# A change to a kernel

A Trainium2 kernel in Tile for eight cores. Each change is traced through the code before it is run; then its result is given, and at the end why.

## The inputs

From the reference program:

~~~python
kernel_name = 'mk_vit_tower_d1_tok_img512_r4_f4bdf6'
~~~

The reference program's inputs, by name, type and shape, before any split over the cores:

~~~text
x: bfloat16 [128, 3, 196, 196]
L0_tok_W: bfloat16 [128, 588]
L0_tok_b: bfloat16 [128]
L0_tok_token: bfloat16 [1, 128]
L0_tok_pos: bfloat16 [197, 128]
L0_attn_lambda_real: bfloat16 [128]
L0_attn_lambda_imag: bfloat16 [128]
L0_attn_B: bfloat16 [128, 128, 2]
L0_attn_C: bfloat16 [128, 128, 2]
L0_attn_D: bfloat16 [128]
L0_attn_log_step: bfloat16 [128, 1]
L0_ffn_w_gating: bfloat16 [128, 6]
L0_ffn_gamma: bfloat16 [128]
L0_ffn_w1: bfloat16 [6, 128, 512]
L0_ffn_w2: bfloat16 [6, 512, 128]
~~~

## The kernel

This version passes the check below. Parts that the changes do not touch are left out, as marked.

~~~python
import math
from concourse import bass, mybir
from concourse.replica_groups import get_cc_xor_peer_info
F32 = mybir.dt.float32
BF16 = mybir.dt.bfloat16
I32 = mybir.dt.int32
ALU = mybir.AluOpType
ACT = mybir.ActivationFunctionType
AX = mybir.AxisListType
ENG = mybir.EngineType
T = 7
R = 28
NG = 4
CH = 4 * R
E = 6
FR = 3
NB = 12
LN_EPS = 1e-5
def input_shard_spec():
    return {"x": (("core_a", "core_b", "hbm"), None, None, None)}
def kernel(tc, ins, outs):
    nc = tc.nc
    out = outs[0]
    V, S, PE, G, SP = nc.vector, nc.scalar, nc.tensor, nc.gpsimd, nc.sync
    x = ins["x"]
    with (
# ... lines 27 to 30 left out
        tc.tile_pool(name="dram", bufs=1, space=bass.MemoryType.DRAM) as dp,
# ... lines 32 to 35 left out
    ):
        with tc.manual_schedule():
            colb = cp.tile([128, 8], BF16, name="colb")
            def pcolumn(eng, k, ap):
                eng.dma_start(out=colb[:, k:k + 1], in_=ap)
            def one_d(n):
                return ins[n].rearrange("(p o) -> p o", o=1)
            def iota_i(shape, pattern, base, mult, name):
                ti = cp.tile(shape, I32, name=name + "i")
                G.iota(ti[:], pattern, base=base, channel_multiplier=mult)
                return ti
            def iota_f(shape, pattern, base, mult, name):
                ti = iota_i(shape, pattern, base, mult, name)
                tf = cp.tile(shape, F32, name=name)
                V.tensor_copy(tf[:], ti[:])
                return tf
            NA = T + 1
            NT = NA + R + 1
            warm = cp.tile([128, 1], F32, name="warm")
            V.memset(warm[:], 0.0)
            S.activation(warm[:], warm[:], ACT.Exp)
            pcolumn(SP, 3, ins["L0_attn_log_step"][:, :])
            pcolumn(SP, 1, one_d("L0_attn_lambda_real"))
            pcolumn(SP, 2, one_d("L0_attn_lambda_imag"))
            wsb = cp.tile([128, 588], BF16, name="wsb")
            S.dma_start(out=wsb[:], in_=ins["L0_tok_W"][:, :])
            dif = iota_f([128, 128], [[1, 128]], 0, -1, "dif")
            idx = iota_f([128, NT], [[1, NT]], 0, 0, "idx")
            bsb = cp.tile([128, 128, 2], BF16, name="bsb")
            G.dma_start(out=bsb[:], in_=ins["L0_attn_B"][:, :, :])
            csb = cp.tile([128, 128, 2], BF16, name="csb")
            G.dma_start(out=csb[:], in_=ins["L0_attn_C"][:, :, :])
            possb = cp.tile([98, 2, 128], BF16, name="possb")
            G.dma_start(out=possb[:], in_=ins["L0_tok_pos"][1:197, :].rearrange("(k p) h -> p k h", p=98))
            pcolumn(G, 0, one_d("L0_tok_b"))
            pcolumn(G, 6, ins["L0_tok_token"].rearrange("o p -> p o"))
            pcolumn(G, 7, ins["L0_tok_pos"][0:1, :].rearrange("o p -> p o"))
            pcolumn(G, 4, one_d("L0_attn_D"))
            wgs = cp.tile([128, E], BF16, name="wgs")
            G.dma_start(out=wgs[:], in_=ins["L0_ffn_w_gating"][:, :])
            pcolumn(G, 5, one_d("L0_ffn_gamma"))
            zero = cp.tile([128, NB * 128], BF16, name="zero")
            G.memset(zero[:], 0.0)
            xds = [dp.tile([NB * 128, 128], BF16, name=f"xd{g}") for g in range(2)]
            w1 = cp.tile([128, E, 512], BF16, name="w1")
            w2 = cp.tile([128, E, 4, 128], BF16, name="w2")
            xts = []
            for g in range(NG):
                xt = xp.tile([106, 2, 14, 196], BF16, name="xt")
                for b in range(4):
                    for c in range(3):
                        q0 = 64 * (b // 2) + 14 * c
                        (S if g == 0 and b > 1 else SP).dma_start(
                            out=xt[q0:q0 + 14, b % 2, :, :],
                            in_=x[4 * g + b, c].rearrange("(r p) w -> p r w", p=14),
                        )
                xts.append(xt)
                if g == 1:
                    SP.dma_start(out=w1[:], in_=ins["L0_ffn_w1"].rearrange("e d h -> d e h"))
                    SP.dma_start(out=w2[:], in_=ins["L0_ffn_w2"].rearrange("e (h c) d -> h e c d", c=4))
                    SP.dma_start(out=xds[0][:].rearrange("(p b) d -> p (b d)", p=128), in_=zero[:])
            SP.dma_start(out=xds[1][:].rearrange("(p b) d -> p (b d)", p=128), in_=zero[:])
            ident = cp.tile([128, 128], BF16, name="ident")
            V.tensor_scalar(ident[:], dif[:], 0.0, None, ALU.is_equal)
            scol = cp.tile([128, 3], F32, name="scol")
            V.tensor_copy(scol[:], colb[:, 1:4])
            cre, cim, cls_ = [scol[:, k:k + 1] for k in range(3)]
            wdup = cp.tile([128, 14, 106], BF16, name="wdup")
            G.memset(wdup[:, :, 42:64], 0.0)
            wv = wsb[:].rearrange("h (m q) -> h q m", q=14)
            V.tensor_copy(wdup[:, :, 0:42], wv)
            V.tensor_copy(wdup[:, :, 64:106], wv)
            wt = cp.tile([128, 14, 128], BF16, name="wt")
            pws = []
            for k in range(2):
                pw = pfr.tile([128, 7, 128], BF16, name="pw", tag="fr")
                for q in range(7):
                    PE.transpose(pw[0:106, q, :], wdup[:, 7 * k + q, :], ident[:])
                pws.append(pw)
            V.tensor_scalar(idx[:, NA:NT], idx[:, NA:NT], float(-NA), float(T), ALU.add, ALU.mult)
            step = cp.tile([128, 1], F32, name="step")
            S.activation(step[:], cls_, ACT.Exp)
            th = cp.tile([128, 1], F32, name="th")
            V.tensor_mul(th[:], cim, step[:])
            dec = cp.tile([128, 1], F32, name="dec")
            V.tensor_mul(dec[:], cre, step[:])
            mag = cp.tile([128, NA], F32, name="mag")
            S.activation(mag[:], idx[:, 0:NA], ACT.Exp, scale=dec[:])
            ang = cp.tile([128, NT], F32, name="ang")
            V.tensor_scalar(ang[:], idx[:], th[:], None, ALU.mult)
            kk = cp.tile([128, NT], F32, name="kk")
# ... lines 127 to 135 left out
            col = cp.tile([128, 5], F32, name="col")
# ... lines 137 to 139 left out
            ppos = pfr.tile([128, 196], BF16, name="ppos", tag="fr")
            for k in range(2):
                PE.transpose(ppos[:, 98 * k:98 * k + 98], possb[:, k, :], ident[0:98, 0:98])
            post = cp.tile([128, T, R], F32, name="post")
            V.tensor_scalar(post[:], ppos[:].rearrange("h (r i) -> h i r", i=T), cb, None, ALU.add)
            hcls = cp.tile([128, 1], F32, name="hcls")
            V.tensor_add(hcls[:], ctok, cpos0)
            sn = cp.tile([128, NT], F32, name="sn")
            S.activation(sn[:], ang[:], ACT.Sin)
            cs = cp.tile([128, NT], F32, name="cs")
# ... lines 150 to 153 left out
            pre = cp.tile([128, NA], F32, name="pre")
            V.tensor_mul(pre[:], mag[:], cs[:, 0:NA])
            pim = cp.tile([128, NA], F32, name="pim")
            V.tensor_mul(pim[:], mag[:], sn[:, 0:NA])
            ctab, stab = cs[:, NA:NT], sn[:, NA:NT]
            dg = cp.tile([128, 2, NA, 128], BF16, name="dg")
# ... lines 160 to 162 left out
            cent = cp.tile([128, 128], BF16, name="cent")
            V.tensor_scalar(cent[:], dif[:], 0.0, -1.0 / 128, ALU.is_equal, ALU.add)
            identf = cp.tile([128, 128], F32, name="identf")
            V.tensor_scalar(identf[:], dif[:], 0.0, None, ALU.is_equal)
            ltri = cp.tile([128, 128], BF16, name="ltri")
            V.tensor_scalar(ltri[:], dif[:], 0.0, None, ALU.is_gt)
            avg = cp.tile([128, 1], BF16, name="avg")
            V.memset(avg[:], 1.0 / 128)
            sgn = cp.tile([128, 2, R + 1], F32, name="sgn")
            dtab = cp.tile([128, 2, 4, R + 1], F32, name="dtab")
            G.memset(dtab[:], 0.0)
            ones = cp.tile([128, 128], BF16, name="ones")
            G.memset(ones[:], 1.0)
            one6 = cp.tile([128, E], F32, name="one6")
            G.memset(one6[:], 1.0)
            prioi = iota_i([128, T, E], [[0, T], [-1, E]], E, 0, "prio")
            thri = iota_i([128, E, T], [[0, E], [128, T]], 0, 0, "thr")
            bidxi = iota_i([1, NB, E], [[1, NB], [0, E]], 0, 0, "bidx")
            ccs = [cp.tile([128, 128], BF16, name=f"cc{k}") for k in range(2)]
            for k in range(2):
                G.tensor_copy(ccs[k][:], csb[:, :, k])
            pgw = pfr.tile([128, E], F32, name="pgw", tag="fr")
            PE.matmul(pgw[:], lhsT=cent[:], rhs=wgs[:], start=True, stop=True)
            wg7 = cp.tile([128, E + 1], BF16, name="wg7")
            V.tensor_copy(wg7[:, 0:E], pgw[:])
            V.memset(wg7[:, E:E + 1], 1.0 / 128)
            vmask = cp.tile([128, 8, E], BF16, name="vmask")
            valid_mask(nc, vmask)
            gt = cp.tile([128, 2, T, 128], BF16, name="gt")
            mm = cp.tile([128, 8, 2, 128], BF16, name="mm")
            kt = cp.tile([128, T, 128], BF16, name="kt")
            HOP = 0.125
            busy = {"PE": 18.0, "V": 21.0, "S": 22.0, "G": 17.0, "SP": 37.0}
            known = {"x0": 18.0, "x1": 23.5, "x2": 34.5, "x3": 40.0}
            banks = []
            consts = {}
            now = [0.0]
            def at(engine, cost, after=None, name=None, take=0, drop=0, lag=0.0, needs=()):
                return engine, cost, after, name, take, drop, lag, needs
            def publish(name):
                known[name] = now[0]
            def run(jobs):
                waiting = list(jobs)
                active = []
                while waiting or active:
                    for j in [j for j in waiting if all(k in known for k in j[2])]:
                        waiting.remove(j)
                        t = max([known[k] for k in j[2]], default=0.0)
                        job = dict(rank=j[0], gen=j[1], done={}, last=t, held=[], base=t)
                        job["next"] = next(job["gen"])
                        active.append(job)
                    best = None
                    for job in active:
                        engine, cost, after, name, take, drop, lag, needs = job["next"]
                        if any(k not in known for k in needs):
                            continue
                        t = job["last"] if after is None else max([job["done"][k] for k in after], default=job["base"])
                        t = max([t] + [known[k] for k in needs]) + HOP
                        at_ = [len(banks) + k - FR for k in range(take)]
                        if any(k >= 0 and banks[k] is None for k in at_):
                            continue
                        t = max([t, busy[engine]] + [banks[k] + HOP for k in at_ if k >= 0])
                        if best is None or (t < best[0] - 0.1) or (t < best[0] + 0.1 and job["rank"] < best[1]["rank"]):
                            best = (t, job)
                    t, job = best
                    engine, cost, after, name, take, drop, lag, needs = job["next"]
                    busy[engine] = t + cost
                    job["last"] = now[0] = t + cost + lag
                    job["done"][name] = t + cost + lag
                    for _ in range(take):
                        job["held"].append(len(banks))
                        banks.append(None)
                    for _ in range(drop):
                        banks[job["held"].pop(0)] = t + cost
                    job["next"] = next(job["gen"], None)
                    if job["next"] is None:
                        active.remove(job)
            def state_space():
                yield at("PE", 0.25, take=1)
                pct = pfr.tile([128, 2, 128], BF16, name="pct", tag="fr")
                for k in range(2):
                    PE.transpose(pct[:, k, :], ccs[k][:], ident[:])
                ca = cp.tile([128, 2, 128], BF16, name="ca")
                cb2 = cp.tile([128, 2, 128], BF16, name="cb2")
# ... lines 247 to 252 left out
                sc = cp.tile([128, 12], F32, name="sc")
# ... lines 254 to 265 left out
                bb = cp.tile([128, 3, 128], BF16, name="bb")
                tmpb = cp.tile([128, 2, 128], F32, name="tmpb")
# ... lines 268 to 274 left out
                for k in range(2):
                    for a0, a1 in ((0, 4), (4, T)):
                        yield at("PE", 0.7, take=1, after=["bb"])
                        pg = pfr.tile([128, 4, 128], F32, name="pg", tag="fr")
# ... lines 279 to 285 left out
                for i in range(0, T, 2):
                    m = min(2, T - i)
                    yield at("PE", 0.6, take=1, after=["ca"])
                    pm = pfr.tile([128, 2, 2, 128], F32, name="pm", tag="fr")
# ... lines 290 to 294 left out
                for a0, a1 in ((0, 4), (4, T)):
                    yield at("PE", 0.5, take=1)
                    pk = pfr.tile([128, 4, 128], F32, name="pk", tag="fr")
                    if a0 == 0:
                        PE.matmul(pk[:, 0, :], lhsT=bb[:, 0, :], rhs=ca[:, 0, :], start=True, stop=False)
                        PE.matmul(pk[:, 0, :], lhsT=bb[:, 1, :], rhs=ca[:, 1, :], start=False, stop=True)
                    f0 = max(a0, 1)
                    for w in range(2):
                        PE.matmul(pk[:, f0 - a0:a1 - a0, :], lhsT=bb[:, w, :], rhs=mm[:, f0 - 1:a1 - 1, w, :],
                                  start=(w == 0), stop=(w == 1))
                    yield at("V" if a0 == 0 else "S", 0.6, drop=1, name=f"kt{a0}")
                    if a0 == 0:
                        V.scalar_tensor_tensor(kt[:, 0, :], identf[:], cD, pk[:, 0, :], ALU.mult, ALU.add)
                    (V.tensor_copy if a0 == 0 else S.copy)(kt[:, f0:a1, :], pk[:, f0 - a0:a1 - a0, :])
                publish("ss")
                yield at("V", 0.9, after=[])
                prio, thr, bidx = [cp.tile(t_.shape, F32, name=f"cf{k}") for k, t_ in enumerate((prioi, thri, bidxi))]
                for to, fr in ((prio, prioi), (thr, thri), (bidx, bidxi)):
                    V.tensor_copy(to[:], fr[:])
                V.tensor_copy(sgn[:, 0, :], stab)
                V.tensor_scalar(sgn[:, 1, :], stab, -1.0, None, ALU.mult)
                V.tensor_scalar(dtab[:, :, :, 1:], dtab[:, :, :, 1:], mag[:, T:T + 1], None, ALU.add)
                consts.update(prio=prio, thr=thr, bidx=bidx)
                publish("consts")
            s0 = cp.tile([128, 2], F32, name="s0")
            HALF = ((0, 4), (4, T))
            def rsqrt(y, a, n, width, tag):
                bits = wp.tile([128, width], I32, name="bits" + tag)
# ... lines 323 to 326 left out
                for _ in range(2):
                    s_ = wp.tile([128, width], F32, name="nsq" + tag)
# ... lines 329 to 334 left out
            def chunked(name, n):
                t_ = wp.tile([128, T * (CH + 1)], BF16, name=name)
                return t_[:, 0:T * n].rearrange("p (i c) -> p i c", i=T)
            recvs = [kp.tile([CH, 7, T * 128], BF16, name=f"recv{g}") for g in range(NG)]
            clsd = dp.tile([1, 128], BF16, name="clsd")
            ogs = [kp.tile([128, T, 128], BF16, name=f"og{g}") for g in range(NG)]
            yds = [dp.tile([NB * 128, 128], BF16, name=f"yd{g}") for g in range(NG)]
            w1f = w1[:].rearrange("d e h -> d (e h)")
            w2f = w2[:].rearrange("h e c d -> h (e c d)")
            def group(g):
                n = CH + 1 if g == 0 else CH
                yield at("PE", 2.2, take=2, needs=[f"x{g}"])
                sm = psm.tile([128, 512], F32, name="sm", tag="sm")
                pva, pvb, pL = sm[:, 0:T], sm[:, 8:8 + T], sm[:, 16:72].rearrange("p (i e) -> p i e", i=T)
                pK = sm[:, 72:120].rearrange("p (i e) -> p i e", i=8)
                pE = sm[:, 128:352].rearrange("p (k c) -> p k c", k=2)
                ps0 = sm[:, 352:354]
                xv = xts[g][:].rearrange("p b r (a i q) -> p q i (b r a)", i=T, q=14)
                hh = chunked("hh", n)
                pes = [pfr.tile([128, 512], F32, name="pe_", tag="fr") for _ in range(2)]
                for q in range(14):
                    if q == 7:
                        yield at("PE", 2.2)
                    for h in range(2):
                        lo_, hi_ = 64 * h, 64 * h + 42
                        PE.matmul(
                            pes[h][:, 0:392].rearrange("p (i s) -> p i s", i=T),
# ... lines 362 to 376 left out
                def norm_stats(src, pv, tag, keep):
                    sq = chunked("sq" + tag, n)
                    pcs = []
                    for k, (lo_, hi_) in enumerate(HALF):
                        yield at("PE", 0.25, take=1, name=f"pc{tag}{k}")
                        pc = pfr.tile([128, 4, 128], F32, name="pc" + tag, tag="fr")
                        pcs.append(pc)
                        PE.matmul(pc[:, 0:hi_ - lo_, 0:n], lhsT=cent[:], rhs=src[:, lo_:hi_, :], start=True, stop=True)
                    for k, (lo_, hi_) in enumerate(HALF):
                        yield at("S", 0.43, after=[f"pc{tag}{k}"], drop=1 if keep is None else 0)
                        S.activation(sq[:, lo_:hi_, :], pcs[k][:, 0:hi_ - lo_, 0:n], ACT.Square)
                        if keep is not None:
                            yield at("S", 0.43, drop=1)
                            S.copy(keep[:, lo_:hi_, :], pcs[k][:, 0:hi_ - lo_, 0:n])
                    yield at("PE", 0.5)
                    for i in range(T):
                        PE.matmul(pv[0:n, i:i + 1], lhsT=sq[:, i, :], rhs=avg[:], start=True, stop=True)
                hc = chunked("hc", n)
                yield from norm_stats(hh, pva, "a", hc)
                rsb = wp.tile([128, T], BF16, name="rsb")
                va = wp.tile([128, T], F32, name="va")
                yield at("V", 0.07)
                V.tensor_scalar(va[0:n], pva[0:n], LN_EPS, None, ALU.add)
                rs = wp.tile([128, T], F32, name="rs")
                yield from rsqrt(rs[0:n], va[0:n], n, T, "a")
# ... lines 402 to 404 left out
                for lo_, hi_ in HALF:
                    yield at("PE", 0.35, take=1, after=["rsb"])
                    pr = pfr.tile([128, 4, 128], F32, name="pr", tag="fr")
                    for i in range(lo_, hi_):
                        PE.matmul(pr[:, i - lo_, 0:n], lhsT=rsb[0:n, i:i + 1].to_broadcast([n, 128]), rhs=ident[0:n, 0:n],
                                  start=True, stop=True)
                    yield at("V", 0.5, drop=1)
                    V.tensor_mul(u[:, lo_:hi_, :], hc[:, lo_:hi_, :], pr[:, 0:hi_ - lo_, 0:n])
                if g == 0:
                    yield at("PE", 0.05, needs=["gt", "consts"])
                    for k in range(2):
                        PE.matmul(ps0[:, k:k + 1], lhsT=gt[:, k, 0, :], rhs=u[:, 0, CH:CH + 1], start=True, stop=True)
                    yield at("V", 0.07)
                    V.tensor_copy(s0[:], ps0)
                prio, thr, bidx = consts["prio"], consts["thr"], consts["bidx"]
                yield at("PE", 0.9, needs=["gt"], name="pE")
                for k in range(2):
                    for i in range(T):
                        PE.matmul(pE[:, k, :], lhsT=gt[:, k, T - 1 - i, :], rhs=u[:, i, 0:CH],
                                  start=(i == 0), stop=(i == T - 1))
                pEv = pE.rearrange("p k (b r) -> p k b r", b=4)
                et = wp.tile([128, 2, 4, R + 1], F32, name="et")
                t2 = wp.tile([128, 2, 4, R], F32, name="t2")
                yield at("V", 0.14, after=[])
                for k in range(2):
                    V.tensor_copy(et[:, k, :, 0], s0[:, k:k + 1].to_broadcast([128, 4]))
                yield at("V", 0.3, after=["pE"])
                V.tensor_mul(et[:].rearrange("p k b r -> p (k b) r")[:, :, 1:], pE.rearrange("p k (b r) -> p (k b) r", b=4),
                             ctab[:, 1:].unsqueeze(1).to_broadcast([128, 8, R]))
                yield at("V", 0.37, after=["pE"])
                for k in range(2):
                    V.tensor_mul(t2[:, k], pEv[:, 1 - k], sgn[:, k, 1:].unsqueeze(1).to_broadcast([128, 4, R]))
                yield at("V", 0.3)
                V.tensor_add(et[:, :, :, 1:], et[:, :, :, 1:], t2[:])
                z = wp.tile([128, 2, 4, R + 1], F32, name="z")
# ... lines 440 to 442 left out
                st = wp.tile([128, 2, 4, R], BF16, name="st")
                t3 = wp.tile([128, 2, 4, R], F32, name="t3")
                t4 = wp.tile([128, 2, 4, R], F32, name="t4")
# ... lines 446 to 454 left out
                for lo_, hi_ in HALF:
                    yield at("PE", 1.7, take=1, after=["st"], needs=["ss"])
                    py = pfr.tile([128, 4, 128], F32, name="py", tag="fr")
                    PE.matmul(py[:, 0:hi_ - lo_, 0:n], lhsT=kt[:, 0, :], rhs=u[:, lo_:hi_, :], start=True, stop=False)
                    for j in range(1, hi_):
                        a0 = max(lo_, j)
                        PE.matmul(py[:, a0 - lo_:hi_ - lo_, 0:CH], lhsT=kt[:, j, :], rhs=u[:, a0 - j:hi_ - j, 0:CH],
                                  start=False, stop=False)
                    for i in range(lo_, hi_):
                        for k in range(2):
                            PE.matmul(py[:, i - lo_, 0:CH], lhsT=mm[:, i, k, :],
                                      rhs=st[:, k].rearrange("p b r -> p (b r)"),
                                      start=False, stop=(i == hi_ - 1 and k == 1))
                    yield at("V", 0.5, drop=1)
                    V.tensor_tensor(h2[:, lo_:hi_, :], py[:, 0:hi_ - lo_, 0:n], hh[:, lo_:hi_, :], ALU.add)
                yield at("PE", 0.5, name="h2")
                for i in range(T):
                    PE.matmul(pL[0:n, i, 0:E + 1], lhsT=h2[:, i, :], rhs=wg7[:], start=True, stop=True)
                yield from norm_stats(h2, pvb, "b", None)
                lg = wp.tile([128, T, E + 1], F32, name="lg")
                yield at("V", 0.12, after=["h2"], name="lg")
                V.tensor_copy(lg[0:n], pL[0:n, :, 0:E + 1])
                h2t = kp.tile([128, T, 128], BF16, name=f"h2t{g}")
                xn = wp.tile([128, T, 128], BF16, name="xn")
                pTs = []
                for k, (lo_, hi_) in enumerate(HALF):
                    yield at("PE", 0.35, take=1, after=["h2"], name=f"pT{k}")
                    pT = pfr.tile([128, 4, 128], F32, name="pT", tag="fr")
                    pTs.append(pT)
                    for i in range(lo_, hi_):
                        PE.matmul(pT[0:n, i - lo_, :], lhsT=h2[:, i, :], rhs=ident[:], start=True, stop=True)
                l6 = lg[0:n, :, 0:E]
                m1 = wp.tile([128, T], F32, name="m1")
                yield at("V", 0.11, after=["lg"])
                V.tensor_reduce(m1[0:n], l6, AX.X, ALU.max)
                w_ = wp.tile([128, T, E], F32, name="w_")
                yield at("V", 0.11)
                V.tensor_tensor(w_[0:n], l6, m1[0:n].unsqueeze(2).to_broadcast([n, T, E]), ALU.is_equal)
                yield at("V", 0.11)
                V.tensor_mul(w_[0:n], w_[0:n], prio[0:n])
                wm = wp.tile([128, T], F32, name="wm")
                yield at("V", 0.11)
                V.tensor_reduce(wm[0:n], w_[0:n], AX.X, ALU.max)
                oh = wp.tile([128, 8, E], BF16, name="oh")
# ... lines 499 to 502 left out
                if g == 0:
                    ohm = cp.tile([128, 8, E], BF16, name="ohm")
# ... lines 505 to 512 left out
                ar = wp.tile([128, 2, T], F32, name="ar")
                yield at("V", 0.07, after=["oh"])
                V.tensor_scalar(ar[0:n, 0, :], pvb[0:n], LN_EPS, None, ALU.add)
                yield at("V", 0.07)
                V.tensor_scalar(ar[0:n, 1, :], pvb[0:n], 1.0 + LN_EPS, LN_EPS * LN_EPS, ALU.mult, ALU.add)
                rr = wp.tile([128, 2, T], F32, name="rr")
                r1, r2 = rr[:, 0, :], rr[:, 1, :]
                yield from rsqrt(rr[0:n].rearrange("p k i -> p (k i)"), ar[0:n].rearrange("p k i -> p (k i)"), n, 2 * T, "b")
                nmr = wp.tile([128, T], F32, name="nmr")
                yield at("V", 0.07, name="nmr")
                V.scalar_tensor_tensor(nmr[0:n], lg[0:n, :, E], -1.0, r2[0:n], ALU.mult, ALU.mult)
                for k, (lo_, hi_) in enumerate(HALF):
                    yield at("S", 0.45, after=["nmr", f"pT{k}"], drop=1)
                    S.copy(h2t[0:n, lo_:hi_, :], pTs[k][0:n, 0:hi_ - lo_, :])
                    for i in range(lo_, hi_):
                        yield at("S", 0.2, name=f"xn{i}")
                        S.activation(xn[0:n, i, :], h2t[0:n, i, :], ACT.Identity, bias=nmr[0:n, i:i + 1],
                                     scale=r2[0:n, i:i + 1])
                cmp_ = wp.tile([128, E, T], F32, name="cmp_")
                yield at("V", 0.11, after=["pK"])
                V.tensor_tensor(cmp_[0:n], pK[0:n, T, :].unsqueeze(2).to_broadcast([n, E, T]), thr[0:n], ALU.is_gt)
                nb = wp.tile([128, E], F32, name="nb")
                yield at("V", 0.11)
                V.tensor_reduce(nb[0:n], cmp_[0:n], AX.X, ALU.add)
                cum = wp.tile([128, E], F32, name="cum")
# ... lines 538 to 540 left out
                V.tensor_tensor(nb[0:n], cum[0:n], nb[0:n], ALU.subtract)
                dst = wp.tile([128, T, E], F32, name="dst")
                yield at("V", 0.11)
                V.scalar_tensor_tensor(dst[0:n], nb[0:n].unsqueeze(1).to_broadcast([n, T, E]), 128.0, pK[0:n, 0:T, :],
                                       ALU.mult, ALU.add)
                yield at("V", 0.11)
                V.tensor_mul(dst[0:n], dst[0:n], oh[0:n, 0:T, :])
                dsf = wp.tile([128, T], F32, name="dsf")
                yield at("V", 0.11)
                V.tensor_reduce(dsf[0:n], dst[0:n], AX.X, ALU.add)
                dsi = kp.tile([128, T], I32, name=f"dsi{g}")
                yield at("V", 0.07, name="dsi")
                V.tensor_copy(dsi[0:n], dsf[0:n])
                xd = xds[g % 2]
# ... lines 555 to 565 left out
                cb_ = wp.tile([1, NB, E], F32, name="cb_")
                yield at("V", 0.12, after=["dsi"])
                V.tensor_tensor(cb_[:], bidx[:], cum[0:1].unsqueeze(1).to_broadcast([1, NB, E]), ALU.is_ge)
                eb = wp.tile([1, NB], F32, name="eb")
                yield at("V", 0.12)
                V.tensor_reduce(eb[:], cb_[:], AX.X, ALU.add)
                ebi = kp.tile([1, NB], I32, name=f"ebi{g}")
                yield at("V", 0.07)
                V.tensor_scalar(ebi[:], eb[:], float(E - 1), 512.0, ALU.min, ALU.mult)
                msk = wp.tile([128, T, E], F32, name="msk")
# ... lines 576 to 579 left out
                dd = wp.tile([128, T, E + 1], F32, name="dd")
# ... lines 581 to 584 left out
                tn = wp.tile([128, T, E + 1], F32, name="tn")
                yield at("S", 0.13)
                S.activation(tn[0:n], dd[0:n], ACT.Tanh, scale=-0.5)
                dn = wp.tile([128, T, E + 1], F32, name="dn")
# ... lines 589 to 596 left out
                gz = wp.tile([128, T], F32, name="gz")
                yield at("V", 0.11)
                V.tensor_reduce(gz[0:n], tn[0:n, :, 0:E], AX.X, ALU.add)
                gate = kp.tile([128, T], F32, name=f"gate{g}")
                yield at("V", 0.08)
                V.scalar_tensor_tensor(gate[0:n], gz[0:n], 1e-9, tn[0:n, :, E], ALU.mult, ALU.add)
                yield at("V", 0.07)
                V.tensor_scalar(gate[0:n], gate[0:n], 1.0, None, ALU.add)
                yield at("V", 0.11)
                V.reciprocal(gate[0:n], gate[0:n])
                live[g] = (n, xd, ebi, dsi, gate, h2t)
                publish(f"front{g}")
            def experts(g):
                n, xd, ebi, dsi, gate, h2t = live.pop(g)
                yd = yds[g]
                if g == 0:
                    yield at("V", 0.93)
                    V.tensor_scalar(w1[:], w1[:], cgam, None, ALU.mult)
                xbs = []
                for b4 in range(NB // 4):
                    yield at("SP", 0.6, after=[], needs=[f"sent{g}"],
                             lag=3.8 if b4 == 0 else 2.2, name=f"xb{b4}")
                    xb = wp.tile([128, 4, 128], BF16, name=f"xb{b4}")
                    xbs.append(xb)
# ... lines 621 to 626 left out
                for b4 in range(NB // 4):
                    yield at("PE", 0.4, after=[f"xb{b4}"] + prev)
                    px = pxy.tile([128, 4, 128], BF16, name="px", tag="xy")
                    for b in range(4):
                        PE.transpose(px[:, b, :], xbs[b4][:, b, :], ident[:])
                    xT = wp.tile([128, 4, 128], BF16, name="xT")
# ... lines 633 to 635 left out
                    for b in range(4):
                        e_ = ev[4 * b4 + b]
                        yield at("PE", 0.35, after=["xT"] + ([f"hd{b - 2}"] if b > 1 else []), name=f"ph{b}")
                        ph = pffn.tile([128, 4, 128], F32, name="ph", tag="ph")
# ... lines 640 to 642 left out
                        hd = wp.tile([128, 4, 128], BF16, name=f"hd{b}")
# ... lines 644 to 646 left out
                    pyb = pxy.tile([128, 4, 128], F32, name="pyb", tag="xy")
# ... lines 648 to 653 left out
                    yb = wp.tile([128, 4, 128], BF16, name="yb")
                    yield at("S", 0.45, name="yb")
                    S.copy(yb[:], pyb[:])
                    prev = ["yb"]
                    yield at("SP", 0.6, lag=2.2, name=f"yd{b4}")
                    SP.dma_start(out=yd[512 * b4:512 * b4 + 512, :].rearrange("(b p) d -> p b d", p=128), in_=yb[:])
                gg = wp.tile([128, T, 128], BF16, name="gg")
                og = ogs[g]
                for i in range(T):
                    k = n if i == T - 1 else CH
                    yield at("G", 0.94, after=[f"yd{NB // 4 - 1}"], lag=2.0, name=f"gg{i}")
                    G.indirect_dma_start(
                        out=gg[0:k, i, :], out_offset=None, in_=yd[:],
                        in_offset=bass.IndirectOffsetOnAxis(ap=dsi[0:k, i:i + 1], axis=0))
                for i in range(T):
                    k = n if i == T - 1 else CH
                    yield at("V", 0.26, after=[f"gg{i}"], needs=[f"front{g}"], name="og")
                    V.scalar_tensor_tensor(og[0:k, i, :], gg[0:k, i, :], gate[0:k, i:i + 1], h2t[0:k, i, :],
                                           ALU.mult, ALU.add)
                if g == 0:
# ... lines 674 to 683 left out
            links = []
            def exchange(cc, sends, takes):
                for arm in tc.SwitchCoreId([ENG.Pool, ENG.SP], n=128):
                    r = arm.logical % 8
# ... lines 688 to 698 left out
                    for g in range(NG):
                        for b in range(4):
                            dst_ = out[4 * g + b:128:16, 1:197, :].rearrange("k (c i) d -> c k (i d)", i=T)
                            if g in sends:
                                SP.dma_start(out=dst_[:, 0, :],
                                             in_=ogs[g][R * b:R * b + R].rearrange("p i d -> p (i d)"))
                            if g in takes:
                                SP.dma_start(out=dst_[:, 1:8, :], in_=recvs[g][R * b:R * b + R, :, :])
            with tc.collective(replica_groups=[list(range(8))], shared_outs=[r[:] for r in recvs], sems=NG) as cc:
                links.append(cc)
                jobs = [(0.5, state_space(), [])]
                for g in range(NG):
                    jobs.append((10 * g, group(g), [f"emb{g - 1}"] * (g > 0) + [f"front{g - 2}"] * (g > 1)))
                    jobs.append((10 * g + 15, experts(g), [f"front{g}"] + [f"sentout{g - 1}"] * (g > 0)))
                run(jobs)
def valid_mask(nc, m):
    nc.gpsimd.memset(m[:], 1.0)
    nc.gpsimd.affine_select(out=m[:, 0:T - 1, :], in_=m[:, 0:T - 1, :], pattern=[[0, T - 1], [0, E]],
                            compare_op=ALU.is_gt, fill=0.0, base=CH, channel_multiplier=-1)
~~~

## The check

Each version is built for the chip and then run in the instruction-level simulator with its race detector on. The run must end, and the outputs must be finite and agree with the reference within bounds. A version can fail by a data race, a semaphore race, a deadlock, NaN or inf, wrong values, a read of memory that it has not written, or a refusal by the build. The simulator fills memory that was never written with NaN and refuses most reads of bytes that still belong to an earlier tile. Tile gives a tile its slot at its first write; tiles of one tag take their slots in the order in which the code first writes them, while other ready work may be reordered; a deadlock over slots is found when the kernel is built.

## Change 1, to the kernel above

~~~diff
--- before.py
+++ after.py
@@ -59,12 +59,26 @@
             pcolumn(SP, 2, one_d("L0_attn_lambda_imag"))
             wsb = cp.tile([128, 588], BF16, name="wsb")
             S.dma_start(out=wsb[:], in_=ins["L0_tok_W"][:, :])
+            wdup = cp.tile([128, 14, 106], BF16, name="wdup")
+            G.memset(wdup[:, :, 42:64], 0.0)
             dif = iota_f([128, 128], [[1, 128]], 0, -1, "dif")
             idx = iota_f([128, NT], [[1, NT]], 0, 0, "idx")
             bsb = cp.tile([128, 128, 2], BF16, name="bsb")
             G.dma_start(out=bsb[:], in_=ins["L0_attn_B"][:, :, :])
             csb = cp.tile([128, 128, 2], BF16, name="csb")
             G.dma_start(out=csb[:], in_=ins["L0_attn_C"][:, :, :])
+            xts = []
+            def load_images(g):
+                xt = xp.tile([106, 2, 14, 196], BF16, name="xt")
+                for b in range(4):
+                    for c in range(3):
+                        q0 = 64 * (b // 2) + 14 * c
+                        (G if g == 0 and b == 3 else SP).dma_start(
+                            out=xt[q0:q0 + 14, b % 2, :, :],
+                            in_=x[4 * g + b, c].rearrange("(r p) w -> p r w", p=14),
+                        )
+                xts.append(xt)
+            load_images(0)
             possb = cp.tile([98, 2, 128], BF16, name="possb")
             G.dma_start(out=possb[:], in_=ins["L0_tok_pos"][1:197, :].rearrange("(k p) h -> p k h", p=98))
             pcolumn(G, 0, one_d("L0_tok_b"))
@@ -75,33 +89,19 @@
             G.dma_start(out=wgs[:], in_=ins["L0_ffn_w_gating"][:, :])
             pcolumn(G, 5, one_d("L0_ffn_gamma"))
             zero = cp.tile([128, NB * 128], BF16, name="zero")
-            G.memset(zero[:], 0.0)
             xds = [dp.tile([NB * 128, 128], BF16, name=f"xd{g}") for g in range(2)]
             w1 = cp.tile([128, E, 512], BF16, name="w1")
             w2 = cp.tile([128, E, 4, 128], BF16, name="w2")
-            xts = []
-            for g in range(NG):
-                xt = xp.tile([106, 2, 14, 196], BF16, name="xt")
-                for b in range(4):
-                    for c in range(3):
-                        q0 = 64 * (b // 2) + 14 * c
-                        (S if g == 0 and b > 1 else SP).dma_start(
-                            out=xt[q0:q0 + 14, b % 2, :, :],
-                            in_=x[4 * g + b, c].rearrange("(r p) w -> p r w", p=14),
-                        )
-                xts.append(xt)
+            for g in range(1, NG):
+                load_images(g)
                 if g == 1:
                     SP.dma_start(out=w1[:], in_=ins["L0_ffn_w1"].rearrange("e d h -> d e h"))
                     SP.dma_start(out=w2[:], in_=ins["L0_ffn_w2"].rearrange("e (h c) d -> h e c d", c=4))
-                    SP.dma_start(out=xds[0][:].rearrange("(p b) d -> p (b d)", p=128), in_=zero[:])
-            SP.dma_start(out=xds[1][:].rearrange("(p b) d -> p (b d)", p=128), in_=zero[:])
             ident = cp.tile([128, 128], BF16, name="ident")
             V.tensor_scalar(ident[:], dif[:], 0.0, None, ALU.is_equal)
             scol = cp.tile([128, 3], F32, name="scol")
             V.tensor_copy(scol[:], colb[:, 1:4])
             cre, cim, cls_ = [scol[:, k:k + 1] for k in range(3)]
-            wdup = cp.tile([128, 14, 106], BF16, name="wdup")
-            G.memset(wdup[:, :, 42:64], 0.0)
             wv = wsb[:].rearrange("h (m q) -> h q m", q=14)
             V.tensor_copy(wdup[:, :, 0:42], wv)
             V.tensor_copy(wdup[:, :, 64:106], wv)
@@ -181,20 +181,18 @@
             ccs = [cp.tile([128, 128], BF16, name=f"cc{k}") for k in range(2)]
             for k in range(2):
                 G.tensor_copy(ccs[k][:], csb[:, :, k])
-            pgw = pfr.tile([128, E], F32, name="pgw", tag="fr")
-            PE.matmul(pgw[:], lhsT=cent[:], rhs=wgs[:], start=True, stop=True)
+            G.memset(zero[:], 0.0)
             wg7 = cp.tile([128, E + 1], BF16, name="wg7")
-            V.tensor_copy(wg7[:, 0:E], pgw[:])
-            V.memset(wg7[:, E:E + 1], 1.0 / 128)
             vmask = cp.tile([128, 8, E], BF16, name="vmask")
-            valid_mask(nc, vmask)
             gt = cp.tile([128, 2, T, 128], BF16, name="gt")
             mm = cp.tile([128, 8, 2, 128], BF16, name="mm")
             kt = cp.tile([128, T, 128], BF16, name="kt")
+            for xd in xds:
+                SP.dma_start(out=xd[:].rearrange("(p b) d -> p (b d)", p=128), in_=zero[:])
             HOP = 0.125
             busy = {"PE": 18.0, "V": 21.0, "S": 22.0, "G": 17.0, "SP": 37.0}
             known = {"x0": 18.0, "x1": 23.5, "x2": 34.5, "x3": 40.0}
-            banks = []
+            banks = [0.0] * FR
             consts = {}
             now = [0.0]
             def at(engine, cost, after=None, name=None, take=0, drop=0, lag=0.0, needs=()):
@@ -208,7 +206,7 @@
                     for j in [j for j in waiting if all(k in known for k in j[2])]:
                         waiting.remove(j)
                         t = max([known[k] for k in j[2]], default=0.0)
-                        job = dict(rank=j[0], gen=j[1], done={}, last=t, held=[], base=t)
+                        job = dict(rank=j[0], gen=j[1], done={}, last=t, base=t)
                         job["next"] = next(job["gen"])
                         active.append(job)
                     best = None
@@ -218,10 +216,9 @@
                             continue
                         t = job["last"] if after is None else max([job["done"][k] for k in after], default=job["base"])
                         t = max([t] + [known[k] for k in needs]) + HOP
-                        at_ = [len(banks) + k - FR for k in range(take)]
-                        if any(k >= 0 and banks[k] is None for k in at_):
+                        if take > len(banks):
                             continue
-                        t = max([t, busy[engine]] + [banks[k] + HOP for k in at_ if k >= 0])
+                        t = max([t, busy[engine]] + [b + HOP for b in sorted(banks)[:take]])
                         if best is None or (t < best[0] - 0.1) or (t < best[0] + 0.1 and job["rank"] < best[1]["rank"]):
                             best = (t, job)
                     t, job = best
@@ -229,11 +226,9 @@
                     busy[engine] = t + cost
                     job["last"] = now[0] = t + cost + lag
                     job["done"][name] = t + cost + lag
-                    for _ in range(take):
-                        job["held"].append(len(banks))
-                        banks.append(None)
-                    for _ in range(drop):
-                        banks[job["held"].pop(0)] = t + cost
+                    banks.sort()
+                    del banks[:take]
+                    banks.extend([t + cost] * drop)
                     job["next"] = next(job["gen"], None)
                     if job["next"] is None:
                         active.remove(job)
@@ -307,6 +302,13 @@
                         V.scalar_tensor_tensor(kt[:, 0, :], identf[:], cD, pk[:, 0, :], ALU.mult, ALU.add)
                     (V.tensor_copy if a0 == 0 else S.copy)(kt[:, f0:a1, :], pk[:, f0 - a0:a1 - a0, :])
                 publish("ss")
+                yield at("PE", 0.1, take=1, after=[])
+                pgw = pfr.tile([128, E], F32, name="pgw", tag="fr")
+                PE.matmul(pgw[:], lhsT=cent[:], rhs=wgs[:], start=True, stop=True)
+                yield at("V", 0.1, drop=1)
+                V.tensor_copy(wg7[:, 0:E], pgw[:])
+                V.memset(wg7[:, E:E + 1], 1.0 / 128)
+                valid_mask(nc, vmask)
                 yield at("V", 0.9, after=[])
                 prio, thr, bidx = [cp.tile(t_.shape, F32, name=f"cf{k}") for k, t_ in enumerate((prioi, thri, bidxi))]
                 for to, fr in ((prio, prioi), (thr, thri), (bidx, bidxi)):
@@ -344,11 +346,6 @@
             def group(g):
                 n = CH + 1 if g == 0 else CH
                 yield at("PE", 2.2, take=2, needs=[f"x{g}"])
-                sm = psm.tile([128, 512], F32, name="sm", tag="sm")
-                pva, pvb, pL = sm[:, 0:T], sm[:, 8:8 + T], sm[:, 16:72].rearrange("p (i e) -> p i e", i=T)
-                pK = sm[:, 72:120].rearrange("p (i e) -> p i e", i=8)
-                pE = sm[:, 128:352].rearrange("p (k c) -> p k c", k=2)
-                ps0 = sm[:, 352:354]
                 xv = xts[g][:].rearrange("p b r (a i q) -> p q i (b r a)", i=T, q=14)
                 hh = chunked("hh", n)
                 pes = [pfr.tile([128, 512], F32, name="pe_", tag="fr") for _ in range(2)]
@@ -391,6 +388,12 @@
                     yield at("PE", 0.5)
                     for i in range(T):
                         PE.matmul(pv[0:n, i:i + 1], lhsT=sq[:, i, :], rhs=avg[:], start=True, stop=True)
+                yield at("PE", 0.0, needs=[f"placed{g - 2}"] if g > 1 else [])
+                sm = psm.tile([128, 512], F32, name="sm", tag="sm")
+                pva, pvb, pL = sm[:, 0:T], sm[:, 8:8 + T], sm[:, 16:72].rearrange("p (i e) -> p i e", i=T)
+                pK = sm[:, 72:120].rearrange("p (i e) -> p i e", i=8)
+                pE = sm[:, 128:352].rearrange("p (k c) -> p k c", k=2)
+                ps0 = sm[:, 352:354]
                 hc = chunked("hc", n)
                 yield from norm_stats(hh, pva, "a", hc)
                 rsb = wp.tile([128, T], BF16, name="rsb")
@@ -416,16 +419,17 @@
                         PE.matmul(ps0[:, k:k + 1], lhsT=gt[:, k, 0, :], rhs=u[:, 0, CH:CH + 1], start=True, stop=True)
                     yield at("V", 0.07)
                     V.tensor_copy(s0[:], ps0)
-                prio, thr, bidx = consts["prio"], consts["thr"], consts["bidx"]
-                yield at("PE", 0.9, needs=["gt"], name="pE")
+                    publish("s0")
+                yield at("PE", 0.9, needs=["gt", "consts"], name="pE")
                 for k in range(2):
                     for i in range(T):
                         PE.matmul(pE[:, k, :], lhsT=gt[:, k, T - 1 - i, :], rhs=u[:, i, 0:CH],
                                   start=(i == 0), stop=(i == T - 1))
+                prio, thr, bidx = consts["prio"], consts["thr"], consts["bidx"]
                 pEv = pE.rearrange("p k (b r) -> p k b r", b=4)
                 et = wp.tile([128, 2, 4, R + 1], F32, name="et")
                 t2 = wp.tile([128, 2, 4, R], F32, name="t2")
-                yield at("V", 0.14, after=[])
+                yield at("V", 0.14, after=[], needs=["s0"])
                 for k in range(2):
                     V.tensor_copy(et[:, k, :, 0], s0[:, k:k + 1].to_broadcast([128, 4]))
                 yield at("V", 0.3, after=["pE"])
@@ -467,6 +471,7 @@
                                       start=False, stop=(i == hi_ - 1 and k == 1))
                     yield at("V", 0.5, drop=1)
                     V.tensor_tensor(h2[:, lo_:hi_, :], py[:, 0:hi_ - lo_, 0:n], hh[:, lo_:hi_, :], ALU.add)
+                publish(f"scanned{g}")
                 yield at("PE", 0.5, name="h2")
                 for i in range(T):
                     PE.matmul(pL[0:n, i, 0:E + 1], lhsT=h2[:, i, :], rhs=wg7[:], start=True, stop=True)
@@ -476,13 +481,13 @@
                 V.tensor_copy(lg[0:n], pL[0:n, :, 0:E + 1])
                 h2t = kp.tile([128, T, 128], BF16, name=f"h2t{g}")
                 xn = wp.tile([128, T, 128], BF16, name="xn")
-                pTs = []
                 for k, (lo_, hi_) in enumerate(HALF):
                     yield at("PE", 0.35, take=1, after=["h2"], name=f"pT{k}")
                     pT = pfr.tile([128, 4, 128], F32, name="pT", tag="fr")
-                    pTs.append(pT)
                     for i in range(lo_, hi_):
                         PE.matmul(pT[0:n, i - lo_, :], lhsT=h2[:, i, :], rhs=ident[:], start=True, stop=True)
+                    yield at("S", 0.45, drop=1, name="h2t")
+                    S.copy(h2t[0:n, lo_:hi_, :], pT[0:n, 0:hi_ - lo_, :])
                 l6 = lg[0:n, :, 0:E]
                 m1 = wp.tile([128, T], F32, name="m1")
                 yield at("V", 0.11, after=["lg"])
@@ -522,10 +527,8 @@
                 yield at("V", 0.07, name="nmr")
                 V.scalar_tensor_tensor(nmr[0:n], lg[0:n, :, E], -1.0, r2[0:n], ALU.mult, ALU.mult)
                 for k, (lo_, hi_) in enumerate(HALF):
-                    yield at("S", 0.45, after=["nmr", f"pT{k}"], drop=1)
-                    S.copy(h2t[0:n, lo_:hi_, :], pTs[k][0:n, 0:hi_ - lo_, :])
                     for i in range(lo_, hi_):
-                        yield at("S", 0.2, name=f"xn{i}")
+                        yield at("S", 0.2, after=["nmr", "h2t"], name=f"xn{i}")
                         S.activation(xn[0:n, i, :], h2t[0:n, i, :], ACT.Identity, bias=nmr[0:n, i:i + 1],
                                      scale=r2[0:n, i:i + 1])
                 cmp_ = wp.tile([128, E, T], F32, name="cmp_")
@@ -541,6 +544,7 @@
                 V.tensor_tensor(nb[0:n], cum[0:n], nb[0:n], ALU.subtract)
                 dst = wp.tile([128, T, E], F32, name="dst")
                 yield at("V", 0.11)
+                publish(f"placed{g}")
                 V.scalar_tensor_tensor(dst[0:n], nb[0:n].unsqueeze(1).to_broadcast([n, T, E]), 128.0, pK[0:n, 0:T, :],
                                        ALU.mult, ALU.add)
                 yield at("V", 0.11)
@@ -607,7 +611,7 @@
                 live[g] = (n, xd, ebi, dsi, gate, h2t)
                 publish(f"front{g}")
             def experts(g):
-                n, xd, ebi, dsi, gate, h2t = live.pop(g)
+                n, xd, ebi, dsi, gate, h2t = live[g]
                 yd = yds[g]
                 if g == 0:
                     yield at("V", 0.93)
@@ -657,11 +661,15 @@
                     prev = ["yb"]
                     yield at("SP", 0.6, lag=2.2, name=f"yd{b4}")
                     SP.dma_start(out=yd[512 * b4:512 * b4 + 512, :].rearrange("(b p) d -> p b d", p=128), in_=yb[:])
+                publish(f"ffn{g}")
+            def combine(g):
+                n, xd, ebi, dsi, gate, h2t = live.pop(g)
+                yd = yds[g]
                 gg = wp.tile([128, T, 128], BF16, name="gg")
                 og = ogs[g]
                 for i in range(T):
                     k = n if i == T - 1 else CH
-                    yield at("G", 0.94, after=[f"yd{NB // 4 - 1}"], lag=2.0, name=f"gg{i}")
+                    yield at("G", 0.94, after=[], lag=2.0, name=f"gg{i}")
                     G.indirect_dma_start(
                         out=gg[0:k, i, :], out_offset=None, in_=yd[:],
                         in_offset=bass.IndirectOffsetOnAxis(ap=dsi[0:k, i:i + 1], axis=0))
@@ -708,8 +716,9 @@
                 links.append(cc)
                 jobs = [(0.5, state_space(), [])]
                 for g in range(NG):
-                    jobs.append((10 * g, group(g), [f"emb{g - 1}"] * (g > 0) + [f"front{g - 2}"] * (g > 1)))
-                    jobs.append((10 * g + 15, experts(g), [f"front{g}"] + [f"sentout{g - 1}"] * (g > 0)))
+                    jobs.append((10 * g, group(g), [f"emb{g - 1}"] * (g > 0) + [f"scanned{g - 2}"] * (g > 1)))
+                    jobs.append((10 * g + 1, experts(g), [f"front{g}"] + [f"ffn{g - 1}"] * (g > 0)))
+                    jobs.append((10 * g + 2, combine(g), [f"ffn{g}"] + [f"sentout{g - 1}"] * (g > 0)))
                 run(jobs)
 def valid_mask(nc, m):
     nc.gpsimd.memset(m[:], 1.0)
~~~

### Trace

1. Hunks in order.
- Setup: `wdup` and its G memset move up; `load_images` replaces the loop; image 3 of group 0 moves from S to G and image 2 to SP; `G.memset(zero[:], 0.0)` and both `xds` zero fills move down.
- `pgw`, `wg7` fill and `valid_mask` move into `state_space`, with a `take=1`/`drop=1` pair.
- `run`: `banks` changes from a ring of indices to a list of three free times.
- `group`: `sm` (tag `sm`) is first used later and guarded by `placed{g-2}`; `s0`, `scanned{g}` and `placed{g}` are published; `consts` is needed at `pE`; the `h2t` copies move next to `pT`.
- `experts` is split: the gather half becomes `combine`.
- Job list: group g waits on `scanned{g-2}`, experts g on `ffn{g-1}`, combine g on `ffn{g}` and `sentout{g-1}`.

2. Image loads. For g=0, b=3, c=0..2, `q0` is 64, 78, 92, so G writes `xt[64:106, 1]`; SP writes b=0, 1, 2, the halves `[0:42,0]`, `[0:42,1]`, `[64:106,0]`. All four regions of one tile are written as before and the ranges are disjoint. SP already issued x into `xt`, and the Trainium skill's DMA page says casts belong to GpSimd only, so no cast was involved; a plain copy from GpSimd is legal. Partitions 42 to 63 stay unwritten, and the embedding uses `64*h` to `64*h+42`, which skips them.

3. `wdup`. The gap columns 42:64 are memset by G; V writes 0:42 and 64:106 later; the transposes read afterwards in code. The tile is created before both uses. Closed.

4. `zero`. Is it read before its memset? The memset follows the `ccs` copies and `for xd in xds: SP.dma_start(... in_=zero[:])` follows the memset in code. Tile orders SP after G. In G's queue the memset stands behind the `ccs` copies, which wait on `csb`, a load already queued. The loop name `xd` sits in the kernel scope; `group` assigns its own `xd = xds[g % 2]`, a local. Could SP hold back the fills behind an image load that waits for a slot? Such a wait would be on an embedding, which depends on images and setup, not on any scatter of group 0. No cycle appears there; the scatters are emitted inside `run`, after the fills.

5. `pgw`. Who writes `wg7` before `wg7[:]` is read in `pL`? `state_space` writes it, then publishes `consts`. Every group passes `at("PE", 0.9, needs=["gt", "consts"])` before the logits. The generator body runs to its next yield before another job is resumed, so `wg7` and `vmask` are written in code order before any reader, which come after the scan. `cent` and `wgs` exist from setup. `vmask` is on G in SBUF, legal.

6. `consts` and `s0`. Before, `consts["prio"]` was read ahead of the `pE` yield; now it is read after a yield that needs `consts`. The `s0` read, `et[:, k, :, 0]`, needs `s0`, published after `V.tensor_copy(s0[:], ps0)`. Group 0 publishes it itself before reaching that yield; groups 1 to 3 wait. No loop: group 0's `s0` needs only `gt` and `consts`, from `state_space`.

7. Bank accounting. `FR` is 3, list `[0,0,0]`. Trip one, `pct`: take 1 leaves two; group 0's embedding takes 2, leaving none until drops. Sorting and deleting the first `take` entries gives the earliest free ones. Setup tiles `pw` (two) and `ppos` are finished in code before `run`, so starting with three free is consistent. Does a pool fit Tile? Its slots come from a free pool at the first write, so any released slot serves; a ring is not required. A drop is counted at the yield whose body emits the reader, hence before the next take in code.
Balance: `pT` has one take and one drop per half; `norm_stats` two of each; `pr`, `py` and `pgw` one each. Drops for `pct`, `pg`, `pm` and `pes` are in lines left out.

8. Can the takes lock the builder? `norm_stats` takes pc0 then pc1 before its first drop. Three jobs each holding only pc0 would leave `best` as None. Group g enters after `emb{g-1}` and `scanned{g-2}`; three groups would have to reach their pc0 yields within about 0.25 of each other. With two holders the third slot belongs to someone whose next yield drops it, or goes to one holder, which then proceeds. An exact replay cannot be formed with lines missing; the coincidence is narrow.

9. `sm`. Groups 0 and 1 must already hold one each in the passing version, since group 1 began after `emb0` while group 0 still had PE writes of `sm` to make; so at least two slots exist. Group 2 asks after `placed0`. That publish stands before the `dst` instruction that reads `pK`; is the read therefore emitted too late? The generator keeps running past `publish` to its next yield, so the read is in the code first. Earlier reads of `pvb` (`ar`) and `pL` (`lg`) precede it. Lines 576 to 579, 581 to 584 and 589 to 596 are left out; the visible logits copy is `lg`. The move also places `sm` before `pva` is used by `norm_stats(hh, pva, "a", hc)`; the embedding lines 362 to 376 are partly unseen.
Does group 2 wait while holding `fr` slots? The printed `pes` are its only ones, with the drops in the unseen lines before `emb`.

10. Early start of group g. Which `wp` tiles of group g-2 are still live after `scanned{g-2}`? `hh` is last read in `h2 = py + hh`, `u` and `st` in the scan, `hc` and `pr` in `u`; all precede `publish(f"scanned{g}")`. Later names (`lg`, `oh`, `xn`, `gate`) are reached by group g only after its own scan, roughly 20 units later, when g-2's routing of about 8 to 15 is emitted. The depth of `wp` is left out.

11. `xds[g % 2]` reuse. Group 3 scatters into `xds[1]`, which experts 1 must read first. Experts 1 now starts after `ffn0`, sooner than the old `sentout0`; group 3 starts after `scanned1`, sooner than the old `front1`. Could the scatter of group 3 be emitted before the `xb` reads of group 1? Rough times put `ffn0` and that scatter near each other (late seventies), so the printed waits alone do not fix the order. If inverted, Tile would keep code order and group 1 would get group 3's rows. The scatter's yields lie in lines 555 to 565, left out, as does 621 to 626, so a wait on the reads may stand there. The old waits left the same question open, since `front1` comes before `sentout0`. This stays unresolved rather than proved either way. Group 2 against experts 0 is comfortable: experts 0 reads as soon as `sent0` and `front0` are known.

12. `h2t`. Copies on S now come right after each `pT`; `xn` yields have `after=["nmr","h2t"]`, both done names present by then. `xn` reads `h2t`, written earlier in code. No operand changes.

13. `combine`. `live[g]` stays in `experts` and is popped once in `combine`. Gathers read `yd` after `ffn{g}`, published after the third `yd` write was emitted; the DRAM dependency is tracked by Tile, so the gather waits for the DMA. `gg`, `og` and `yd` are all defined. `combine` jobs stay ordered 0,1,2,3 by `sentout{g-1}`, so the sends keep their order; the exchange is partly left out. `experts` jobs stay serial through `ffn{g-1}`, so `xb`, `hd`, `px` and the block registers are not interleaved between groups.

14. Weighing. Nothing printed is a certain fault. The riskiest new access is the reuse of `xds[1]` by group 3 ahead of experts 1's reads, which would give wrong values, closed only if the unseen scatter yields carry a wait. Second is the reuse of `sm`, closed by `needs=[f"placed{g - 2}"]`. Third is a builder stall over `fr`. The new publishes match the earlier starts closely, so the forecast is a pass.

Verdict before the run: it passes the check (chance of passing: 70 in 100).

### Result

The version passed the check.

## Why change 1 passed

A near version read memory that it had not written, or went out of bounds:

~~~text
concourse.bass_interp.WorkerFailure: Worker process crashed during simulation: 1 (exit code 1), 2 (exit code 1), 3 (exit code 1), 4 (exit code 1), 5 (exit code 1), 6 (exit code 1), 7 (exit code 1), 8 (exit code 1)
Worker 1 raised RuntimeError: Attempt to read data for sbuf tensor s0_330 (id: 60) accessed memory that's uninitialized
(The other workers' errors are in this exception's `raised`, and on stderr.)
~~~

From that version to this one:

~~~diff
--- before.py
+++ after.py
@@ -420,4 +420,5 @@
                     yield at("V", 0.07)
                     V.tensor_copy(s0[:], ps0)
+                    publish("s0")
                 yield at("PE", 0.9, needs=["gt", "consts"], name="pE")
                 for k in range(2):
@@ -429,5 +430,5 @@
                 et = wp.tile([128, 2, 4, R + 1], F32, name="et")
                 t2 = wp.tile([128, 2, 4, R], F32, name="t2")
-                yield at("V", 0.14, after=[])
+                yield at("V", 0.14, after=[], needs=["s0"])
                 for k in range(2):
                     V.tensor_copy(et[:, k, :, 0], s0[:, k:k + 1].to_broadcast([128, 4]))
~~~

The place most easily broken is `s0`, which only group 0 writes (`V.tensor_copy(s0[:], ps0)`) and every group reads in `et[:, k, :, 0]`. Code order is whatever `run` picks from its modelled times. The reader's yield is `at("V", 0.14, after=[], ...)`: `after=[]` dates it from the job's `base`, not from its previous step, so it looks ready very early.

The change lets group g start after `scanned{g-2}`, lets `pE` wait for `consts`, and replaces the bank ring, so the order of yields shifts. The near version has no `publish("s0")` and no `needs=["s0"]`. Its run stopped with "sbuf tensor s0_330 ... accessed memory that's uninitialized". The message names the tensor, not the pair; the two lines hold back only the `et` copy and what follows it in that job, so a read there in a later group was emitted before group 0's copy. Tile orders accesses as the code writes them, so a read emitted first has no writer to wait for.

With the two lines, `run` skips the reader while `s0` is not in `known`, and `publish` runs after the copy is emitted. The rule comes from the code and the message.

Two of the other moved values have like guards: `consts` is published after `wg7` and `vmask` are written, and `placed{g}` covers the reads of `pK`.

On a chip. No chip run of this version is shown, and a pass in the simulator leaves that open.

The trace in hindsight. The forecast was right, and step 6 holds the deciding line: `s0` is published after its write, and groups 1 to 3 wait. The last step, however, ranked `xds[1]` as "the riskiest new access" and did not name `s0`; the near version's failure shows that `s0` was the fragile one.

Step 8's narrow-coincidence claim was a guess that the passing build closes for this schedule. Step 11's times ("late seventies") were also a guess, resting on left-out lines; the passed run settles that values are right in the simulator. Steps 7, 9 and 10 rested partly on left-out lines.

Step 14's "match the earlier starts closely" is false: group 2 now starts after `scanned0`, published well before `front0`. Its "closed only if the unseen scatter yields carry a wait" is also too strong, since the modelled times in `run` can by themselves put the reads of experts 1 first.

To carry over. When a trace-time scheduler decides the order in which generators emit code, check each value one job writes and others read for a published name that the reader's yield needs, above all where `after=[]` makes the reader look ready early.
